# A change to a kernel

A Trainium2 kernel in raw Bass. Each change is traced through the code before it is run; then its result is given, and at the end why.

## The inputs

From the reference program:

~~~python
kernel_name = 'mk_gnn_preln_d4_gnn_r8_20fe96'
~~~

The reference program's inputs, by name, type and shape:

~~~text
x: float32 [6250, 128]
src: int32 [106250]
dst: int32 [106250]
L0_gnn_mlp_w1: float32 [256, 64]
L0_gnn_mlp_b1: float32 [64]
L0_gnn_mlp_w2: float32 [64, 1]
L0_gnn_mlp_b2: float32 [1]
L0_gnn_conv_w: float32 [128, 128]
L0_gnn_conv_b: float32 [128]
L1_gnn_W1: float32 [128, 256]
L1_gnn_b1: float32 [256]
L1_gnn_W2: float32 [256, 128]
L1_gnn_b2: float32 [128]
L2_gnn_Wm1: float32 [128, 256]
L2_gnn_bm1: float32 [256]
L2_gnn_Wm2: float32 [256, 128]
L2_gnn_bm2: float32 [128]
L2_gnn_Wn1: float32 [256, 256]
L2_gnn_bn1: float32 [256]
L2_gnn_Wn2: float32 [256, 128]
L2_gnn_bn2: float32 [128]
L3_gnn_W0: float32 [128, 128]
L3_gnn_b0: float32 [128]
L3_gnn_W1: float32 [128, 128]
L3_gnn_b1: float32 [128]
L3_gnn_W2: float32 [128, 128]
L3_gnn_b2: float32 [128]
~~~

## The kernel

This version passes the check below. Parts that the changes do not touch are left out, as marked.

~~~python
import concourse.bass as bass
from concourse import mybir
from contextlib import ExitStack
P = 128
N = 6250
E = 106250
D = 128
MH = 64
HID = 256
EPS = 1e-5
WIN_SHIFT = 7
NW = -(-N // P)
NB = NW
T = -(-E // P)
TC = -(-T // P)
TPAD = TC * P
STEPS = T + NW - 1
S = 4
# ... lines 19 to 30 left out
PARTS = 3
MB = 4
MC = -(-NW // MB)
STAT = ((0, 24), (24, NW))
X_PIECES = ((0, 12), (12, 24), (24, 36), (36, N // P))
# ... lines 36 to 57 left out
GROUP_OF = [next(g for g, (w0, w1) in enumerate(GROUP) if w0 <= w < w1) for w in range(DB)]
# ... lines 59 to 74 left out
for n, (w0, w1) in enumerate(SETS):
# ... lines 76 to 82 left out
DONE = [u for u, unit in enumerate(UNITS) if unit[4] in ("whole", "late")]
NUMBER = {u: k for k, u in enumerate(DONE)}
# ... lines 85 to 100 left out
for u, (q, w, c0, c1, kind) in enumerate(UNITS):
# ... lines 102 to 109 left out
for t, (u, c0, c1, n) in enumerate(SUBS):
    START.setdefault(u, t)
    END[u] = t
PIECE_LAST = {n: t for t, (u, c0, c1, n) in enumerate(SUBS) if n is not None}
# ... lines 114 to 128 left out
for k, u in enumerate(DONE):
# ... lines 130 to 161 left out
def after(eng, sem, value):
    if value > 0:
        eng.wait_ge(sem, value)
def pipeline(count, stages):
    for at in range(count + max(lag for lag, _ in stages)):
        for lag, stage in stages:
            if 0 <= at - lag < count:
                stage(at - lag)
def build(nc, a, out):
# ... lines 171 to 173 left out
    table = nc.dram_tensor("table", (NW * P, MH + D), f32, kind="Internal").ap()
# ... lines 175 to 177 left out
    edge_list = [nc.dram_tensor(n, (TPAD, P), i32, kind="Internal").ap() for n in ("src_list", "dst_list")]
# ... lines 179 to 181 left out
    with ExitStack() as ctx, ExitStack() as early:
        def sb(name, shape, dt=f32, at=ctx):
            return at.enter_context(nc.sbuf_tensor(name, shape, dt))
        def sem(name):
            return ctx.enter_context(nc.semaphore(name))
        acc = sb("acc", [P, NB, D])
        needed = sb("needed", [P, EARLIER], i32)
        scattering = sb("scattering", [P, KPAD + KPAD // 2])
        place = scattering[:, 0:KPAD].bitcast(i32)
        count16 = scattering[:, KPAD:].bitcast(f16)
        x_rows = scattering[:, 0:XR * WIDE * D].rearrange("p (r b d) -> p r b d", r=XR, b=WIDE)
        carry_of = sb("carry_of", [P, DB])
        dinv = sb("dinv", [P, 2, NB])
        ident = sb("ident", [P, P])
        stats = sb("stats", [P, MB, nc.vector.BN_STATS_DIM])
        moments = sb("moments", [P, MB, nc.vector.BN_AGGR_DIM])
        rstd = sb("rstd", [P, MB])
        group_iota = sb("group_iota", [P, WIDE * P], f16)
# ... lines 200 to 205 stand in the diff
        dst_rest = room[:, at:at + MB * MH].rearrange("p (b m) -> p b m", b=MB)
        at += MB * MH
        node_stats = room[:, at:at + NW * nc.vector.BN_STATS_DIM].rearrange("p (b c) -> p b c", b=NW)
        at += NW * nc.vector.BN_STATS_DIM
        node_moments = room[:, at:at + NW * nc.vector.BN_AGGR_DIM].rearrange("p (b c) -> p b c", b=NW)
        at += NW * nc.vector.BN_AGGR_DIM
        node_rstd = room[:, at:at + NW]
        at += NW
        shift = room[:, at:at + P]
        at += P
        upto = room[:, at:at + P // 2].bitcast(bf16)
        at += P // 2
        ones_b = room[:, at:at + P // 2].bitcast(bf16)
        at += P // 2
        corner = room[:, at:at + P]
        assert at + P <= DB * P // 2
# ... lines 222 to 234 left out
        w_mlp_cat = sb("w_mlp_cat", [P, 2 * MH], f32, early)
        b_mlp1 = sb("b_mlp1", [P, MH], f32, early)
        w_mlp2 = sb("w_mlp2", [P, MH], f32, early)
# ... lines 238 to 243 left out
        dst_mlp = sb("dst_mlp", [P, NB, PARTS, MH], bf16, early)
# ... lines 245 to 277 left out
        with ExitStack() as first:
            step_iota = sb("step_iota", [P, KPAD], f32, first)
            window_f = sb("window_f", [P, KPAD], f32, first)
            under_rows = sb("under_rows", [P, RING * S * (MH + D) - 2 * KPAD], f32, first)
# ... lines 282 to 297 left out
        with ExitStack() as turned:
            rows_0 = sb("rows_0", [P, RING, S, MH + D], f32, turned)
            onehot_b = sb("onehot_b", [P, HELD, S, P], bf16, turned)
            onehot_t = sb("onehot_t", [P, 2, S, P], bf16, turned)
            pre = sb("pre", [P, 2, S, MH], f32, turned)
            gelu = sb("gelu", [P, 2, S, MH], f32, turned)
            scaled = sb("scaled", [P, 2, S, MH], f32, turned)
# ... lines 305 to 320 left out
        rows_i = lists[:, :, :, :]
# ... lines 322 to 330 left out
        src_mlp = spot[:, REACHED:REACHED + NW * MH].rearrange("p (b m) -> p b m", b=NW)
        assert 3 * TC * P + TC * P // 2 <= REACHED and REACHED + NW * MH <= NB * D
        ps = ctx.enter_context(nc.psum_tensor("ps", [P, 4096], f32))
        BANK = 512
# ... lines 335 to 338 left out
        ps_mlp = ps[:, 4 * BANK:6 * BANK].rearrange("p (r s m) -> p r s m", r=2, m=MH)
        ps_deg = ps[:, 6 * BANK:6 * BANK + NW * (PARTS + 1)]
        ps_inv = ps[:, 4 * BANK:6 * BANK].rearrange("p (r n) -> p r n", r=2)[:, :, 0:S * DB].rearrange("p r (s c) -> p r s c", s=S)
        ps_node_t = ps[:, 0:2 * BANK].rearrange("p (r n) -> p r n", r=2)
        ps_node = ps[:, 2 * BANK:4 * BANK].rearrange("p (r b d) -> p r b d", r=2, b=MB)
# ... lines 344 to 362 left out
        GCN3C = dict(kind="last", conv=w_conv["L3_gnn_W2"], b=b_row["L3_gnn_b2"])
        LAYER = [GCN1, MESSAGE, UPDATE, GCN3A, GCN3B, GCN3C]
        pads_set = sem("pads_set")
        rows_in = sem("rows_in")
        lists_stored = sem("lists_stored")
        iotas = sem("iotas")
        prep = sem("prep")
        reached_set = sem("reached_set")
        tiles_counted = sem("tiles_counted")
        tile_of_set = sem("tile_of_set")
        steps_in = sem("steps_in")
        rows_set = sem("rows_set")
        edges_turned = sem("edges_turned")
        steps_set = sem("steps_set")
        x_in = [sem(f"x_in{k}") for k in range(2)]
        node_weights_in = sem("node_weights_in")
# ... lines 379 to 385 stand in the diff
        node_multiplied = sem("node_multiplied")
        first_parts = sem("first_parts")
        node_taken = sem("node_taken")
        src_mlp_set = sem("src_mlp_set")
        node_table_stored = sem("node_table_stored")
        conv_fed = sem("conv_fed")
        conv_scaled = sem("conv_scaled")
        conv_turned = sem("conv_turned")
        conv_turned_sb = sem("conv_turned_sb")
        conv_multiplied = sem("conv_multiplied")
        conv_taken = sem("conv_taken")
        conv_variances = sem("conv_variances")
        conv_roots = sem("conv_roots")
        conv_normed = sem("conv_normed")
        conv_first = sem("conv_first")
        conv_written = sem("conv_written")
        slotted = sem("slotted")
        cleared = sem("cleared")
        acc_set = sem("acc_set")
# ... lines 405 to 456 left out
        x_new = sem("x_new")
        merged = sem("merged")
        reduced = sem("reduced")
        neg_set = sem("neg_set")
        spare_set = sem("spare_set")
        sourced = sem("sourced")
        turned = sem("turned")
        turn_taken = sem("turn_taken")
        aux_set = sem("aux_set")
        other_set = sem("other_set")
        upped = sem("upped")
        hidden_set = sem("hidden_set")
        downed = sem("downed")
        d_taken = sem("d_taken")
        tabled = sem("tabled")
        d_var = sem("d_var")
# ... lines 473 to 479 stand in the diff
            return [(a, b) for a, b in ((c0, w), (w + 1, c1)) if a < b] if c0 <= w < c1 else [(c0, c1)]
        ZEROINGS = sum(len(zeroings(w, half)) for w in range(BLOCKS) for half in range(2)) + DB + 1
        block = ctx.enter_context(nc.Block())
        def node_blocks(i):
            return i * MB, min((i + 1) * MB, NW)
        def rows_gathered(eng, g):
            eng.wait_ge(gathered[g % RING], 16 * S * (g // RING + 1))
        def counted(g):
            return range(COLS * g // GROUPS, COLS * (g + 1) // GROUPS)
        def windows(g, engine):
            at = window_of[READ_FROM:READ_FROM + 1, bass.ds(g * S, S)]
            return nc.values_load_multi_w_load_instructions(
                at, engines=[engine], min_val=0, max_val=NW - 1,
                skip_runtime_bounds_check_because="a step's window is at most the last one, as the merge path has it")[1]
        SPARE_PIECES = {}
        for n, (u, c0, c1) in enumerate(PIECES):
# ... lines 496 to 527 left out
        def stored_parts(k):
            q, g, w0, w1, kind = place_of(k)
            return [(w0, w1 - 1, P), (w1 - 1, w1, N - (w1 - 1) * P)] if q == LAYERS - 1 and w1 == DB else [(w0, w1, P)]
        def kept_before(n):
            return 16 * sum(len(stored_parts(X_USES[m])) for m in range(n % XR, n, XR))
        @block.sync
        def _(sp):
            full = (TC - 1) * P
            rest_rows = E // P - full
            whole = N // P
            for e, name in enumerate(("src", "dst")):
                sp.dma_start(rows_i[:, e, 0:TC - 1, :],
                             a[name][0:full * P].rearrange("(c p j) -> p c j", p=P, j=P)).then_inc(rows_in, 16)
            sp.wait_ge(pads_set, 2)
            for e, name in enumerate(("src", "dst")):
                sp.dma_start(rows_i[0:rest_rows, e, TC - 1, :],
                             a[name][full * P:(full + rest_rows) * P].rearrange("(p j) -> p j", j=P)).then_inc(rows_in, 16)
# ... lines 545 to 556 stand in the diff
                sp.wait_ge(h_set, i + 1)
                sp.dma_start(to[:, :, MH:MH + D], h[:, b0:b1, :]).then_inc(node_table_stored, 16)
                sp.wait_ge(src_mlp_set, i + 1)
                sp.dma_start(to[:, :, 0:MH], src_mlp[:, b0:b1, :]).then_inc(node_table_stored, 16)
                if i == STEPS_READ:
                    sp.wait_ge(low_set, 1)
                    sp.dma_start(low_list.rearrange("(c p) j -> p c j", p=P), low_b[:, :, :]).then_inc(low_stored, 16)
            sp.wait_ge(zero_set, 2)
            for g in range(GROUPS):
                rows_gathered(sp, g)
                sp.dma_start(h_rows[g].rearrange("p (s d) -> p s d", s=S), rows_0[:, g % RING, :, MH:MH + D]).then_inc(rows_kept[g % RING], 16)
                sp.wait_ge(onehots, g + 1)
                sp.dma_start(onehot_list[g].rearrange("p (s e) -> p s e", s=S), onehot_b[:, g % HELD, :, :]).then_inc(onehot_kept[g % HELD], 16)
                w = g // 2
                if w < BLOCKS:
                    for c0, c1 in zeroings(w, g % 2):
                        sp.dma_start(adj_rows[w, :, c0 * P:c1 * P], zero16[:, 0:(c1 - c0) * P]).then_inc(zeroed, 16)
# ... lines 574 to 591 left out
            for i in range(MC):
                b0, b1 = node_blocks(i)
                sp.wait_ge(conv_taken, i + 1)
                sp.dma_start(x_list[b0 * P:b1 * P, :].rearrange("(b p) d -> p b d", p=P), x[:, b0:b1, :]).then_inc(x_stored, 16)
            for n, (u, c0, c1) in enumerate(PIECES):
# ... lines 597 to 614 left out
            sp.wait_ge(node_table_stored, 32 * MC)
            sp.wait_ge(low_stored, 16)
            sp.wait_ge(lists_stored, 32)
# ... lines 618 to 620 left out
        def _(pool):
# ... lines 622 to 631 left out
            nc.gpsimd.affine_select(out=ident[:, :], in_=ones[:, :], compare_op=ALU.is_equal, fill=0.0, base=0,
# ... lines 633 to 638 left out
            nc.gpsimd.tensor_copy(ident_b[:, :], ident[:, :]).then_inc(iotas, 1)
            nc.gpsimd.tensor_copy(window_iota_b[:, :], window_iota[:, :]).then_inc(iotas, 1)
            nc.gpsimd.affine_select(out=shift[:, :], in_=ident[:, :], compare_op=ALU.not_equal, fill=-1.0, base=1,
# ... lines 642 to 655 left out
            nc.gpsimd.tensor_copy(ident16[:, :], ident[:, :]).then_inc(zero_set, 1)
            nc.gpsimd.memset(zero16[:, :], 0.0).then_inc(zero_set, 1)
            pool.wait_ge(tile_of_set, 1)
            pool.wait_ge(lists_stored, 32)
            for e in range(2):
                for c in range(TC):
                    nc.gpsimd.indirect_dma_start(out=rows_s[:, e, c, :], out_offset=None, in_=edge_list[e][:, :],
# ... lines 663 to 678 left out
            pool.wait_ge(node_table_stored, 32 * MC)
# ... lines 680 to 704 left out
                                       ).then_inc(x_kept[n % XR], 16)
                    else:
                        pool.dma_start(to[b0 * P:b0 * P + some, :], x_rows[0:some, n % XR, b0 - w0, :]).then_inc(x_kept[n % XR], 16)
            for s in range(S):
                pool.wait_ge(scattered[s], 16 * SCATTERS)
            pool.wait_ge(x_stored, 16 * MC)
            pipeline(len(X_USES), [(0, load_x), (1, store_x)])
        @block.scalar
        def _(act):
            node_loads = [(w_mlp_cat[:, 0:MH], a["L0_gnn_mlp_w1"][0:D, :]), (w_mlp_cat[:, MH:2 * MH], a["L0_gnn_mlp_w1"][D:2 * D, :]),
                          (b_mlp1[:, :], a["L0_gnn_mlp_b1"].partition_broadcast(P)),
                          (w_mlp2[:, :], a["L0_gnn_mlp_w2"].rearrange("m o -> (m o)").partition_broadcast(P)),
                          (b_mlp2[:, :], a["L0_gnn_mlp_b2"].partition_broadcast(P))]
            for where, what in node_loads:
                act.dma_start(where, what).then_inc(node_weights_in, 16)
            loads = [(w[:, :], a[n][:, :]) for n, w in list(w_conv.items()) + list(w_up.items())]
# ... lines 721 to 745 stand in the diff
                nc.scalar.copy(onehot_t[:, g % 2], ps_onehot_t[:, g % 2]).then_inc(e_turned_sb, 1)
            def gelu_group(g):
                act.wait_ge(e_pre, g + 1)
                after(act, e_scaled, g - 1)
                nc.scalar.activation(gelu[:, g % 2], pre[:, g % 2], ACT.Gelu).then_inc(e_gelu, 1)
            def tanh_group(g):
                act.wait_ge(e_logit, g + 1)
# ... lines 753 to 759 stand in the diff
                    act.wait_ge(low_stored, 16)
                    act.wait_ge(zero_set, 2)
                if 0 <= g - CLEARING < NW:
                    nc.scalar.copy(acc[:, g - CLEARING, :], zero16[:, 0:D]).then_inc(cleared, 1)
            pipeline(GROUPS, [(1, copy_onehot), (3, tanh_group), (2, gelu_group), (0, clear_sums)])
            act.wait_ge(inverses, PARTS)
            nc.scalar.activation(dinv[:, :, :], dinv[:, :, :], ACT.Sqrt).then_inc(degree_roots, 1)
            def weigh(g):
                act.wait_ge(picked, g + 1)
                act.wait_ge(onehot_back[g % KEPT], 16 * (g // KEPT + 1))
                after(act, summed, GROUPS + g - SUMS + 1 if g >= SUMS else 0)
                for s in range(S):
                    last = nc.scalar.activation(onehot[:, g % SUMS, s, :], plain[:, g % KEPT, s, :], ACT.Copy, scale=norm[:, g % NORMS, s:s + 1])
                last.then_inc(onehots, 1)
# ... lines 774 to 779 stand in the diff
                for b in range(b0, b1):
                    last = nc.scalar.activation(node_pre[:, i % 2, b - b0, :], node_pre[:, i % 2, b - b0, :], ACT.Copy, scale=dinv[:, 0, b:b + 1])
                last.then_inc(conv_scaled, 1)
            def copy_sums(i):
                b0, b1 = node_blocks(i)
                act.wait_ge(conv_turned, i + 1)
                after(act, conv_multiplied, i - 1)
                nc.scalar.copy(node_t[:, i % 2, 0:(b1 - b0) * P], ps_node_t[:, i % 2, 0:(b1 - b0) * P]).then_inc(conv_turned_sb, 1)
            def take_roots(i):
                act.wait_ge(conv_variances, i + 1)
                nc.scalar.activation(rstd[:, :], rstd[:, :], ACT.Sqrt).then_inc(conv_roots, 1)
            def keep_norms(i):
                b0, b1 = node_blocks(i)
                act.wait_ge(conv_normed, i + 1)
                nc.scalar.activation(tab[0][:, b0:b1, 0, :], conv_norm[:, i % 2, 0:b1 - b0, :], ACT.Relu).then_inc(conv_first, 1)
            pipeline(MC, [(0, scale_sums), (3, keep_norms), (0, copy_sums), (2, take_roots)])
            roots = [0]
            def take_root():
                roots[0] += 1
                act.wait_ge(d_var, roots[0])
                nc.scalar.activation(rstd_d[:, :], rstd_d[:, :], ACT.Sqrt).then_inc(d_root, 1)
            def copy_aux(k):
# ... lines 802 to 810 left out
                if kind == "message":
                    nc.scalar.activation(to, of, ACT.Relu).then_inc(other_set, 1)
                    act.wait_ge(sourced, k - GS + 1)
                    nc.scalar.activation(acc[:, w0:w1, :], source[:, 0:w1 - w0, :], ACT.Relu).then_inc(acc_set, 1)
                else:
                    nc.scalar.copy(to, of).then_inc(other_set, 1)
            def relu_hidden(k):
# ... lines 818 to 820 left out
                for half in range(2):
                    last = nc.scalar.activation(hidden[:, half, 0:(w1 - w0) * P], ps_up[:, half, 0:(w1 - w0) * P], ACT.Relu,
                                                bias=LAYER[q]["up_b"][:, half:half + 1])
                last.then_inc(hidden_set, 1)
            def widen(t):
                if t < len(SUBS) and not BY_DVE[t]:
                    to, of = cast(act, t)
                    nc.scalar.copy(to, of).then_inc(cast_act, 1)
# ... lines 829 to 839 left out
                    if step == 2:
                        take_root()
        @block.tensor
        def _(pe):
            pe.wait_ge(iotas, 18)
            pe.wait_ge(reached_set, 1)
            for k0 in range(0, KPAD, KPAD // 2):
                for c in range(TC):
                    nc.tensor.matmul(ps_tile_halves[:, k0 // (KPAD // 2), :], ones_b, reached[:, c, k0:k0 + KPAD // 2],
                                     start=(c == 0), stop=(c == TC - 1))
            for k in range(TC):
                for c in range(TC):
                    last = nc.tensor.matmul(ps_tile_t[:, k:k + 1], reached[:, c, k * P:(k + 1) * P], ones_b[:, 0:1],
                                            start=(c == 0), stop=(c == TC - 1))
            last.then_inc(tiles_counted, 1)
            pe.wait_ge(in_sets_set, 1)
# ... lines 856 to 865 stand in the diff
                pe.wait_ge(node_turned_sb, i + 1)
                after(pe, node_taken, i - 1)
                after(pe, first_parts, i - 1)
                for b in range(b1 - b0):
                    last = nc.tensor.matmul(ps_node[:, i % 2, b, :], node_t[:, i % 2, b * P:(b + 1) * P], w_mlp_cat[:, :], start=True, stop=True)
                last.then_inc(node_multiplied, 1)
            def turn_steps(i):
                if i == STEPS_READ:
                    pe.wait_ge(rows_set, 1)
                    for e in range(2):
                        for c in range(TC):
# ... lines 877 to 883 stand in the diff
                for c in range(TC):
                    last = nc.tensor.transpose(ps_edges[:, e, c * P:(c + 1) * P], rows_n[:, e, c, :], ident[:, :])
            last.then_inc(nat_turned, 1)
            pe.wait_ge(nat_set, 1)
            ends = dst_nat[:, RUN_TILES - 1:RUN_TILES - 1 + RUN_TILES * SLOTS:RUN_TILES]
            for k in range(2):
                first, last = k * (KPAD // 2), (k + 1) * (KPAD // 2)
                off = 1 if k == 0 else 0
                if off:
                    nc.tensor.matmul(ps_changes[:, 0, 0:1], shift, dst_nat[:, 0:1], start=True, stop=True)
                nc.tensor.matmul(ps_changes[:, k, off:], shift, dst_nat[:, first + off:last], start=True, stop=False)
                nc.tensor.matmul(ps_changes[:, k, off:], corner, dst_nat[:, first + off - 1:last - 1], start=False, stop=True)
            nc.tensor.matmul(ps_carry_b, ident[:, P - 1:P].to_broadcast([P, P]), ends, start=True, stop=True)
            nc.tensor.matmul(ps_carry_p[0:SLOTS, :], ends, ident[:, P - 1:P], start=True, stop=True).then_inc(nat_changes, 1)
            pe.wait_ge(changed_set, 1)
            pe.wait_ge(zero_set, 2)
# ... lines 900 to 908 left out
            pe.wait_ge(first_parts, MC)
            pe.wait_ge(node_taken, MC)
            batches = [0]
            def spread_keys(g):
                while batches[0] * KEY_BATCH < min(COLS, COLS * (g + 2) // GROUPS):
# ... lines 914 to 916 left out
                    for i in range(KEY_BATCH):
                        t = b * KEY_BATCH + i
                        last = nc.tensor.transpose(ps_key[b % KEY_RING][:, i, :], key[:, t:t + 1].to_broadcast([P, P]), ident[:, :])
# ... lines 920 to 927 left out
            def dst_half(g):
# ... lines 929 to 931 left out
                for s in range(S):
                    for part in range(PARTS):
                        last = nc.tensor.matmul(ps_mlp[:, g % 2, s, :], onehot_t[:, g % 2, s, :],
                                                dst_mlp[:, bass.ds(window[s], 1), part, :].rearrange("p o m -> p (o m)"),
                                                start=(part == 0), stop=(part == PARTS - 1))
                last.then_inc(e_dst, 1)
            def add_no_degrees(begin):
                nc.tensor.matmul(ps_deg, zero16[:, 0:P].bitcast(bf16), zero16[:, 0:NW * (PARTS + 1)].bitcast(bf16),
# ... lines 940 to 944 left out
                    last = nc.tensor.matmul(ps_deg[:, bass.ds(window[s] * (PARTS + 1), PARTS + 1)], onehot_b[:, g % HELD, s, :],
                                            weight_parts[:, g % 2, s, :], start=False, stop=False)
                last.then_inc(summed, 1)
            def spread_inverses(g):
                pe.wait_ge(low_turned, g + 1)
                after(pe, picked, g - 1)
                for s in range(S):
                    for part in range(PARTS):
                        last = nc.tensor.matmul(ps_inv[:, g % 2, s, :], low_t[:, g % 2, s, :], inv_parts[:, part, :],
                                                start=part == 0, stop=part == PARTS - 1)
                last.then_inc(spread, 1)
            def sum_rows(g):
                pe.wait_ge(onehots, GROUPS + g + 1)
                after(pe, added, (g - SUMS + 1) * S)
                pe.wait_ge(rows_back[g % RING], 16 * (g // RING + 1))
                for s in range(S):
# ... lines 961 to 967 stand in the diff
            pipeline(GROUPS, [(4, sum_degrees), (1, dst_half), (0, spread_keys), (0, turn_onehots)])
            add_no_degrees(False)
# ... lines 970 to 975 stand in the diff
                after(pe, conv_turned_sb, i - 1)
                for b in range(b1 - b0):
                    last = nc.tensor.transpose(ps_node_t[:, i % 2, b * P:(b + 1) * P], node_pre[:, i % 2, b, :], ident[:, :])
                last.then_inc(conv_turned, 1)
            def multiply_sums(i):
                b0, b1 = node_blocks(i)
                pe.wait_ge(conv_turned_sb, i + 1)
                after(pe, conv_taken, i - 1)
                for b in range(b1 - b0):
                    nc.tensor.matmul(ps_node[:, i % 2, b, :], ident[:, :], b_row["L0_gnn_conv_b"][:, :], start=True, stop=False)
                    last = nc.tensor.matmul(ps_node[:, i % 2, b, :], node_t[:, i % 2, b * P:(b + 1) * P], w_conv["L0_gnn_conv_w"][:, :],
                                            start=False, stop=True)
                last.then_inc(conv_multiplied, 1)
            pipeline(MC, [(0, turn_sums), (1, multiply_sums)])
            seen = [0]
            def add_sources(t):
# ... lines 992 to 1036 left out
            def turn_sum(k):
# ... lines 1038 to 1040 left out
                for b in range(w1 - w0):
                    last = nc.tensor.transpose(ps_turn[:, b, :], source_t[:, b * P:(b + 1) * P], ident[:, :])
                last.then_inc(turned, 1)
            def set_aux(k):
# ... lines 1045 to 1050 left out
                for w in range(w0, w1):
                    of = {"gcn1": dinv[:, 1, w:w + 1].to_broadcast([P, P]), "message": source[:, w - w0, :], "update": acc[:, w, :]}[kind]
                    last = nc.tensor.transpose(ps_aux[:, w - w0, :], of, ident[:, :])
# ... lines 1054 to 1106 left out
        def _(dve):
# ... lines 1108 to 1112 left out
            nc.vector.memset(rows_i[:, 0, TC - 1, :], 0).then_inc(pads_set, 1)
            nc.vector.memset(rows_i[:, 1, TC - 1, :], FAR).then_inc(pads_set, 1)
# ... lines 1115 to 1119 left out
            dve.wait_ge(rows_in, 16 * 6)
            link(nc.vector.tensor_scalar(last_window_i[:, :], rows_i[:, 1, :, P - 1], WIN_SHIFT, None, ALU.arith_shift_right))
            link(nc.vector.tensor_copy(last_window[:, :], last_window_i[:, :]))
            dve.wait_ge(iotas, 18)
            link(nc.vector.scalar_tensor_tensor(last_step[:, :], last_window[:, :], float(NW - 1), tile_iota[:, :],
                                                ALU.min, ALU.add))
            for c in range(TC):
                last = nc.vector.tensor_scalar(reached[:, c, :], step_iota[:, :], last_step[:, c:c + 1], None, ALU.is_gt)
            last.then_inc(reached_set, 1)
            for n in range(EARLIER):
                last = nc.vector.tensor_scalar(in_sets[:, n, :], last_window[:, :], float(SETS[n][1]), None, ALU.is_lt)
            link(last)
            nc.vector.tensor_reduce(in_sets_p[:, :], in_sets[:, :, :], AX.X, ALU.add).then_inc(in_sets_set, 1)
            def node_stats_of(n):
                for b in range(*STAT[n]):
                    last = nc.vector.bn_stats(node_stats[:, b, :], x[:, b, :])
                link(last)
                for b in range(*STAT[n]):
                    last = nc.vector.bn_aggr(node_moments[:, b, :], node_stats[:, b, :])
                link(last)
                b0, b1 = STAT[n]
                nc.vector.tensor_scalar(node_rstd[:, b0:b1], node_moments[:, b0:b1, 1], EPS, None, ALU.add).then_inc(variances, 1)
            def invert_roots(n):
# ... lines 1143 to 1155 stand in the diff
            dve.wait_ge(needed_counted, 1)
            link(nc.vector.tensor_copy(needed[:, :], ps_needed))
            link(nc.vector.tensor_scalar(needed[:, :], needed[:, :], BATCH_SHIFT, None, ALU.arith_shift_right))
# ... lines 1159 to 1172 stand in the diff
                nc.vector.tensor_tensor(src_mlp[:, b0:b1, :], ps_node[:, i % 2, 0:b1 - b0, 0:MH],
                                        b_mlp1[:, :].unsqueeze(1).to_broadcast([P, b1 - b0, MH]), ALU.add).then_inc(src_mlp_set, 1)
            def split_nodes(i):
                b0, b1 = node_blocks(i)
                rest = dst_rest[:, 0:b1 - b0, :]
                dve.wait_ge(first_parts, i + 1)
                nc.vector.tensor_tensor(rest, ps_node[:, i % 2, 0:b1 - b0, MH:2 * MH], dst_mlp[:, b0:b1, 0, :], ALU.subtract).then_inc(node_taken, 1)
                dve.wait_ge(node_taken, i + 1)
                link(nc.vector.tensor_copy(dst_mlp[:, b0:b1, 1, :], rest))
                link(nc.vector.tensor_tensor(dst_mlp[:, b0:b1, 2, :], rest, dst_mlp[:, b0:b1, 1, :], ALU.subtract))
            def read_steps(i):
                if i == STEPS_READ:
                    dve.wait_ge(steps_in, 16 * 2 * TC)
                    link(nc.vector.tensor_scalar(low_i[:, :, :], rows_s[:, 0, :, :], P - 1, None, ALU.bitwise_and))
                    nc.vector.tensor_copy(low_b[:, :, :], low_i[:, :, :]).then_inc(low_set, 1)
                    nc.vector.tensor_copy(rows_f, rows_s).then_inc(rows_set, 1)
            def take_steps(i):
                if i == STEPS_READ:
                    dve.wait_ge(edges_turned, 1)
                    link(nc.vector.tensor_copy(src_of[:, :], ps_edges[:, 0, :]))
# ... lines 1193 to 1199 stand in the diff
            link(nc.vector.tensor_scalar(half_b2[:, :], b_mlp2[:, :], 0.5, None, ALU.mult))
            dve.wait_ge(nat_turned, 1)
            nc.vector.tensor_copy(key[:, :], ps_edges[:, 0, :])
            nc.vector.tensor_copy(dst_nat[:, :], ps_edges[:, 1, :]).then_inc(nat_set, 1)
            dve.wait_ge(nat_changes, 1)
            nc.vector.tensor_scalar(changed[:, :].rearrange("p (h k) -> p h k", h=2), ps_changes, 0.0, None,
                                    ALU.not_equal).then_inc(changed_set, 1)
            of_runs = dst_nat[:, RUN_TILES:COLS].rearrange("p (n t) -> p n t", t=RUN_TILES)
            in_runs = carried[:, :].rearrange("p (n t) -> p n t", t=RUN_TILES)
            nc.vector.tensor_copy(carry_p[0:SLOTS, :], ps_carry_p[0:SLOTS, :])
            nc.vector.tensor_tensor(in_runs, of_runs, ps_carry_b.unsqueeze(2).to_broadcast([P, SLOTS, RUN_TILES]), ALU.is_equal)
            link(nc.vector.tensor_scalar(late[:, :], ps_carry_b, float(P * SETS[0][1]), None, ALU.is_ge))
            for n in range(1, EARLIER):
                link(nc.vector.scalar_tensor_tensor(late[:, :], ps_carry_b, float(P * SETS[n][1]), late[:, :], ALU.is_ge, ALU.add))
            link(nc.vector.scalar_tensor_tensor(spare_row[:, :, :], late[:, :].unsqueeze(2).to_broadcast([P, SLOTS, RUN_TILES]), float(P),
                                                spare_row[:, :, :], ALU.mult, ALU.add))
            link(nc.vector.tensor_tensor(spare_row[:, :, :], spare_row[:, :, :], of_runs, ALU.subtract))
            link(nc.vector.tensor_tensor(spare_row[:, :, :], spare_row[:, :, :], in_runs, ALU.mult))
# ... lines 1218 to 1240 left out
            nc.vector.scalar_tensor_tensor(by_half, ps_runs, float(1 << ROW_BITS), by_half, ALU.mult, ALU.add).then_inc(keys_set, 1)
            due = [0]
            def compare():
# ... lines 1244 to 1250 left out
                nc.vector.scalar_tensor_tensor(same[r % 2][:, 0:1, :], ps_key[t // KEY_BATCH % KEY_RING][:, t % KEY_BATCH:t % KEY_BATCH + 1, :], key[:, t:t + 1],
                                               first_weight[:, CROSS - 1:CROSS, :], ALU.is_equal, ALU.mult,
# ... lines 1253 to 1259 left out
            def dedupe(b):
                of, at = count[:, b % 2], place[:, b * BATCH:(b + 1) * BATCH]
                dve.wait_ge(compared, BATCH * (b + 1))
                nc.vector.tensor_scalar(keep[:, :], of, float(NOT_FIRST), -1.0, ALU.is_lt, ALU.mult)
                nc.vector.scalar_tensor_tensor(dumped[:, :], of, float(NOT_FIRST), dump_f[:, :], ALU.is_ge, ALU.mult)
# ... lines 1265 to 1277 left out
            def add_halves(g):
# ... lines 1279 to 1281 left out
                nc.vector.tensor_tensor(pre[:, g % 2], ps_mlp[:, g % 2, 0:S, :], rows_0[:, g % RING, :, 0:MH], ALU.add).then_inc(e_pre, 1)
            def reduce_logits(g):
                dve.wait_ge(e_gelu, g + 1)
                nc.vector.tensor_tensor(scaled[:, g % 2], gelu[:, g % 2], w_mlp2[:, :].unsqueeze(1).to_broadcast([P, S, MH]),
                                        ALU.mult).then_inc(e_scaled, 1)
# ... lines 1287 to 1289 left out
            def write_weights(g):
                dve.wait_ge(e_tanh, g + 1)
                now, left, split = new_weight[:, g % 2], rest[:, g % 2], weight_parts[:, g % 2]
                nc.vector.tensor_scalar(now, tanh_half[:, g % 2], 0.5, 0.5, ALU.mult, ALU.add).then_inc(splitting, 1)
# ... lines 1294 to 1300 left out
                nc.vector.tensor_tensor(left, now, split[:, :, 0], ALU.subtract).then_inc(splitting, 1)
# ... lines 1302 to 1306 left out
                nc.vector.tensor_tensor(split[:, :, 2], left, split[:, :, 1], ALU.subtract).then_inc(e_weight, 1)
            pipeline(GROUPS, [(4, write_weights), (3, reduce_logits), (2, add_halves), (0, write_onehots)])
            dedupe(COLS // BATCH - 1)
            dve.wait_ge(degrees_set, 2)
            link(nc.vector.tensor_copy(deg[:, 0:NW, :], ps_deg.rearrange("p (w c) -> p w c", w=NW)))
# ... lines 1312 to 1320 left out
            nc.vector.tensor_tensor(dinv[:, :, :], dinv[:, :, :], deg_ok[:, :, :], ALU.mult).then_inc(inverses, 1)
            dve.wait_ge(inverses, PARTS + 2)
            link(nc.vector.tensor_copy(inv_parts[:, 0, :], dinv[:, 0, 0:DB]))
            link(nc.vector.tensor_tensor(inv_left[:, :], dinv[:, 0, 0:DB], inv_parts[:, 0, :], ALU.subtract))
            link(nc.vector.tensor_copy(inv_parts[:, 1, :], inv_left[:, :]))
            nc.vector.tensor_tensor(inv_parts[:, 2, :], inv_left[:, :], inv_parts[:, 1, :], ALU.subtract).then_inc(inverses, 1)
            nc.vector.tensor_scalar(carry_of[0:SLOTS, :], chunk_iota[0:SLOTS, 0, :], -float(P), carry_p[0:SLOTS, 0:1], ALU.mult, ALU.add)
            link(nc.vector.tensor_tensor(h[:, 0:NW, :], h[:, 0:NW, :], dinv[:, 0, 0:NW].unsqueeze(2).to_broadcast([P, NW, D]), ALU.mult))
# ... lines 1329 to 1333 left out
            def pick(g):
                j = g % 2
                dve.wait_ge(spread, g + 1)
                for s in range(S):
                    k = g * S + s
                    last = nc.vector.scalar_tensor_tensor(inv_all[:, s, :], chunk_iota[:, 0, :], chunk_of[:, k:k + 1],
                                                          ps_inv[:, j, s, :], ALU.is_equal, ALU.mult,
# ... lines 1341 to 1344 left out
                nc.vector.tensor_tensor(norm[:, g % NORMS, :], inv_src[:, j, :], weight[:, g * S:(g + 1) * S], ALU.mult).then_inc(picked, 1)
# ... lines 1346 to 1351 left out
            dve.wait_ge(cleared, NW)
# ... lines 1353 to 1361 left out
            def add_sums(i):
                b0, b1 = node_blocks(i)
                after(dve, conv_turned, i - 1)
                nc.vector.tensor_tensor(node_pre[:, i % 2, 0:b1 - b0, :], acc[:, b0:b1, :], h[:, b0:b1, :], ALU.add).then_inc(conv_fed, 1)
            def add_result(i):
                b0, b1 = node_blocks(i)
                dve.wait_ge(conv_multiplied, i + 1)
                nc.vector.tensor_tensor(x[:, b0:b1, :], x[:, b0:b1, :], ps_node[:, i % 2, 0:b1 - b0, :], ALU.add).then_inc(conv_taken, 1)
# ... lines 1370 to 1377 left out
            def norm_result(i):
                b0, b1 = node_blocks(i)
                dve.wait_ge(conv_roots, i + 1)
                link(nc.vector.reciprocal(rstd[:, :], rstd[:, :]))
                link(nc.vector.tensor_tensor(rstd[:, 0:b1 - b0], rstd[:, 0:b1 - b0], dinv[:, 1, b0:b1], ALU.mult))
                for b in range(b0, b1):
                    last = nc.vector.tensor_scalar(conv_norm[:, i % 2, b - b0, :], x[:, b, :], moments[:, b - b0, 0:1], rstd[:, b - b0:b - b0 + 1],
                                                   ALU.subtract, ALU.mult)
                last.then_inc(conv_normed, 1)
                dve.wait_ge(conv_normed, i + 1)
            def split_result(i):
                b0, b1 = node_blocks(i)
                dve.wait_ge(conv_first, i + 1)
                nc.vector.scalar_tensor_tensor(tab[0][:, b0:b1, 1, :], conv_norm[:, i % 2, 0:b1 - b0, :], 0.0, tab[0][:, b0:b1, 0, :],
                                               ALU.max, ALU.subtract).then_inc(conv_written, 1)
            pipeline(MC, [(4, split_result), (0, add_sums), (3, norm_result), (2, add_result)])
            dve.wait_ge(conv_written, MC)
# ... lines 1395 to 1397 left out
            nc.vector.tensor_scalar(neg_ident[:, :], ident[:, :], -1.0, None, ALU.mult).then_inc(neg_set, 1)
# ... lines 1399 to 1406 left out
            def normalize(at, into, many):
# ... lines 1408 to 1410 left out
                for b in range(many):
                    last = nc.vector.tensor_scalar(into[:, b, :], at[:, b, :], moments_d[:, b, 0:1], rstd_d[:, b:b + 1], ALU.subtract, ALU.mult)
# ... lines 1413 to 1417 left out
            def split(table, hi, lo, signal):
                link(nc.vector.tensor_copy(hi, table))
                nc.vector.tensor_tensor(lo, table, hi, ALU.subtract).then_inc(signal, 1)
# ... lines 1421 to 1452 left out
            def take_sums(k):
# ... lines 1454 to 1459 left out
                if kind == "gcn1":
                    dve.wait_ge(other_set, k + 1)
                    nc.vector.tensor_tensor(to, of, other_t[:, 0:n], ALU.mult).then_inc(reduced, 1)
# ... lines 1463 to 1470 left out
            def take_turned(k):
# ... lines 1472 to 1476 left out
                nc.vector.tensor_tensor(at, ps_turn[:, 0:many, :], inverses_of(w0, w1), ALU.mult).then_inc(turn_taken, 1)
# ... lines 1478 to 1486 left out
            def take_down(k, step):
# ... lines 1488 to 1502 left out
                if kind == "gcn1" and step == 0:
                    taken(nc.vector.tensor_tensor(at, of, inv, ALU.mult))
# ... lines 1505 to 1514 left out
                elif kind == "update" and step == 2:
                    normalize(x_at(k), work, many).then_inc(x_new, 1)
                    dve.wait_ge(x_new, k - 2 * GS + 1)
                    link(nc.vector.scalar_tensor_tensor(at, at, 0.0, inv, ALU.max, ALU.mult))
                elif kind == "gcn3" and step == 0:
                    taken(nc.vector.tensor_tensor(at, of, inv, ALU.mult))
                    link(nc.vector.tensor_tensor(at, at, LAYER[q]["b"][:, :].unsqueeze(1).to_broadcast([P, many, D]), ALU.add))
                    link(nc.vector.scalar_tensor_tensor(at, at, 0.0, inv, ALU.max, ALU.mult))
                elif kind == "last":
                    x_now = x_at(k)
                    taken(nc.vector.tensor_tensor(at, of, inv, ALU.mult))
                    link(nc.vector.tensor_tensor(at, at, LAYER[q]["b"][:, :].unsqueeze(1).to_broadcast([P, many, D]), ALU.add))
                    nc.vector.tensor_tensor(x_now, x_now, at, ALU.add).then_inc(x_new, 1)
                else:
                    if k == 0:
                        dve.wait_ge(x_stored, 16 * MC)
# ... lines 1531 to 1578 left out
~~~

## The check

Each version is built for the chip and then run in the instruction-level simulator with its race detector on. The run must end, and the outputs must be finite and agree with the reference within bounds. A version can fail by a data race, a semaphore race, a deadlock, NaN or inf, wrong values, a read of memory that it has not written, or a refusal by the build. The simulator fills memory that was never written with NaN and refuses most reads of bytes that still belong to an earlier tile. The race detector takes semaphore waits and drains, with what follows from them, as order. Queue order serves between TensorE's matmuls and transposes, except in the row-tile case below; on another engine it does not order a compute instruction's write after an earlier compute instruction's read, whatever the distance. It also counts as data races, when nothing orders them, two engines on one PSUM bank and 32-partition quadrant, reads included; two matmuls from different row tiles of one tiling mode into one bank and quadrant; and two Pool instructions in which different Q7 cores both read or both write the same 16 partitions, the cores being counted from each operand's start partition. A wait on an engine's compute instruction covers its earlier compute instructions. Most reads of SBUF or PSUM bytes last written under another tensor's name are refused, padding included.

## Change 1, to the kernel above

~~~diff
--- before.py
+++ after.py
@@ -200,6 +200,7 @@
         spare_sum = sb("spare_sum", [P, DB, P], f16)
         room = spare_sum[:, :, :].rearrange("p c j -> p (c j)").bitcast(f32)
         node_pre = room[:, 0:2 * MB * D].rearrange("p (r b d) -> p r b d", r=2, b=MB)
+        node_shift = room[:, 0:NW]
         node_t = room[:, 2 * MB * D:4 * MB * D].rearrange("p (r n) -> p r n", r=2)
         conv_norm = room[:, 4 * MB * D:6 * MB * D].rearrange("p (r b d) -> p r b d", r=2, b=MB)
         at = 4 * MB * D
@@ -379,7 +380,7 @@
         weights_in = sem("weights_in")
         variances = sem("variances")
         roots_set = sem("roots_set")
-        node_fed = sem("node_fed")
+        node_scaled = sem("node_scaled")
         h_set = sem("h_set")
         node_turned = sem("node_turned")
         node_turned_sb = sem("node_turned_sb")
@@ -473,7 +474,8 @@
         d_root = sem("d_root")
         NODE_LOADS = 5
         LOADS = len(w_conv) + len(w_up) + len(w_down) + 1 + len(b_row) + 2 * len(b_col)
-        STEPS_READ = 8
+        STEPS_READ = 6
+        ROOTS_AT = 3
         CLEARING = 20
         def zeroings(w, half):
             c0, c1 = (0, ZERO_C) if half == 0 else (ZERO_C, DB)
@@ -545,12 +547,13 @@
                 sp.dma_start(rows_i[rest_rows:rest_rows + 1, e, TC - 1, 0:E % P],
                              a[name][(full + rest_rows) * P:E].rearrange("(p j) -> p j", p=1)).then_inc(rows_in, 16)
             for k, (b0, b1) in enumerate(X_PIECES):
+                if k == len(X_PIECES) // 2:
+                    sp.wait_ge(rows_in, 16 * 6)
+                    for e in range(2):
+                        sp.dma_start(edge_list[e].rearrange("(c p) j -> p c j", p=P), rows_i[:, e, :, :]).then_inc(lists_stored, 16)
                 sp.dma_start(x[:, b0:b1, :], a["x"][b0 * P:b1 * P, :].rearrange("(b p) d -> p b d", p=P)).then_inc(x_in[k // 2], 16)
             sp.wait_ge(pads_set, 3)
             sp.dma_start(x[0:N % P, whole, :], a["x"][whole * P:N, :]).then_inc(x_in[-1], 16)
-            sp.wait_ge(rows_in, 16 * 6)
-            for e in range(2):
-                sp.dma_start(edge_list[e].rearrange("(c p) j -> p c j", p=P), rows_i[:, e, :, :]).then_inc(lists_stored, 16)
             for i in range(MC):
                 b0, b1 = node_blocks(i)
                 to = table[b0 * P:b1 * P, :].rearrange("(b p) d -> p b d", p=P)
@@ -721,25 +724,32 @@
             loads += [(w[:, :, :], a[n].rearrange("(h p) d -> p h d", p=P)) for n, w in list(w_down.items()) + [("L2_gnn_Wn1", w_up2)]]
             loads += [(b[:, :], a[n].partition_broadcast(P)) for n, b in b_row.items()]
             loads += [(b[:, k:k + 1], a[n][k * P:(k + 1) * P].rearrange("(p o) -> p o", o=1)) for n, b in b_col.items() for k in range(2)]
+            def take_node_roots(n):
+                b0, b1 = STAT[n]
+                act.wait_ge(variances, n + 1)
+                nc.scalar.activation(node_rstd[:, b0:b1], node_rstd[:, b0:b1], ACT.Sqrt).then_inc(roots_set, 1)
+            def take_later_roots(i):
+                if i == ROOTS_AT:
+                    take_node_roots(1)
+            def norm_nodes(i):
+                b0, b1 = node_blocks(i)
+                act.wait_ge(node_scaled, 1 if b1 <= STAT[0][1] else 2)
+                for b in range(b0, b1):
+                    last = nc.scalar.activation(h[:, b, :], x[:, b, :], ACT.Relu, bias=node_shift[:, b:b + 1], scale=node_rstd[:, b:b + 1])
+                last.then_inc(h_set, 1)
+            def copy_nodes(i):
+                b0, b1 = node_blocks(i)
+                act.wait_ge(node_turned, i + 1)
+                after(act, node_multiplied, i - 1)
+                nc.scalar.copy(node_t[:, i % 2, 0:(b1 - b0) * P], ps_node_t[:, i % 2, 0:(b1 - b0) * P]).then_inc(node_turned_sb, 1)
+            def take_first_part(i):
+                b0, b1 = node_blocks(i)
+                act.wait_ge(src_mlp_set, i + 1)
+                nc.scalar.copy(dst_mlp[:, b0:b1, 0, :], ps_node[:, i % 2, 0:b1 - b0, MH:2 * MH]).then_inc(first_parts, 1)
+            take_node_roots(0)
+            pipeline(MC, [(0, take_later_roots), (3, take_first_part), (0, norm_nodes), (1, copy_nodes)])
             for where, what in loads:
                 act.dma_start(where, what).then_inc(weights_in, 16)
-            for n, (b0, b1) in enumerate(STAT):
-                act.wait_ge(variances, n + 1)
-                nc.scalar.activation(node_rstd[:, b0:b1], node_rstd[:, b0:b1], ACT.Sqrt).then_inc(roots_set, 1)
-            def relu_nodes(i):
-                b0, b1 = node_blocks(i)
-                act.wait_ge(node_fed, i + 1)
-                nc.scalar.activation(h[:, b0:b1, :], node_pre[:, i % 2, 0:b1 - b0, :], ACT.Relu).then_inc(h_set, 1)
-            def copy_nodes(i):
-                b0, b1 = node_blocks(i)
-                act.wait_ge(node_turned, i + 1)
-                after(act, node_multiplied, i - 1)
-                nc.scalar.activation(node_t[:, i % 2, 0:(b1 - b0) * P], ps_node_t[:, i % 2, 0:(b1 - b0) * P], ACT.Relu).then_inc(node_turned_sb, 1)
-            def take_first_part(i):
-                b0, b1 = node_blocks(i)
-                act.wait_ge(src_mlp_set, i + 1)
-                nc.scalar.copy(dst_mlp[:, b0:b1, 0, :], ps_node[:, i % 2, 0:b1 - b0, MH:2 * MH]).then_inc(first_parts, 1)
-            pipeline(MC, [(2, take_first_part), (0, relu_nodes), (0, copy_nodes)])
             def copy_onehot(g):
                 act.wait_ge(e_turned, g + 1)
                 after(act, e_dst, g - 1)
@@ -753,7 +763,6 @@
                 after(act, e_weight, g - 1)
                 nc.scalar.activation(tanh_half[:, g % 2], logit[:, g % 2], ACT.Tanh, bias=half_b2[:, 0:1],
                                      scale=0.5).then_inc(e_tanh, 1)
-            act.wait_ge(weights_in, 16 * LOADS)
             act.wait_ge(steps_set, 1)
             def clear_sums(g):
                 if g == CLEARING:
@@ -774,6 +783,7 @@
             act.wait_ge(inverses, PARTS + 3)
             for g in range(GROUPS):
                 weigh(g)
+            act.wait_ge(weights_in, 16 * LOADS)
             def scale_sums(i):
                 b0, b1 = node_blocks(i)
                 act.wait_ge(conv_fed, i + 1)
@@ -856,10 +866,10 @@
             nc.tensor.matmul(ps_needed, ones[:, :], in_sets_p[:, :], start=True, stop=True).then_inc(needed_counted, 1)
             def turn_nodes(i):
                 b0, b1 = node_blocks(i)
-                pe.wait_ge(node_fed, i + 1)
+                pe.wait_ge(h_set, i + 1)
                 after(pe, node_turned_sb, i - 1)
                 for b in range(b1 - b0):
-                    last = nc.tensor.transpose(ps_node_t[:, i % 2, b * P:(b + 1) * P], node_pre[:, i % 2, b, :], ident[:, :])
+                    last = nc.tensor.transpose(ps_node_t[:, i % 2, b * P:(b + 1) * P], h[:, b0 + b, :], ident[:, :])
                 last.then_inc(node_turned, 1)
             def multiply_nodes(i):
                 b0, b1 = node_blocks(i)
@@ -877,7 +887,7 @@
                             last = nc.tensor.transpose(ps_edges[:, e, c * P:(c + 1) * P], rows_f[:, e, c, :], ident[:, :])
                     last.then_inc(edges_turned, 1)
             pe.wait_ge(node_weights_in, 16 * NODE_LOADS)
-            pipeline(MC, [(0, turn_nodes), (1, multiply_nodes), (1, turn_steps)])
+            pipeline(MC, [(0, turn_nodes), (1, multiply_nodes), (2, turn_steps)])
             pe.wait_ge(rows_set, 2)
             pe.wait_ge(steps_set, 1)
             for e in range(2):
@@ -961,7 +971,6 @@
                     last = nc.tensor.matmul(products[:, g % SUMS, s, :], onehot[:, g % SUMS, s, :], rows[:, g % RING, s, :],
                                             start=True, stop=True)
                 last.then_inc(summed, 1)
-            pe.wait_ge(weights_in, 16 * LOADS)
             pe.wait_ge(zero_set, 2)
             add_no_degrees(True)
             pe.wait_ge(degrees_set, 1)
@@ -970,6 +979,7 @@
             pe.wait_ge(inverses, PARTS + 3)
             pipeline(GROUPS, [(0, spread_inverses), (2, sum_rows)])
             pe.wait_ge(added, GROUPS * S)
+            pe.wait_ge(weights_in, 16 * LOADS)
             def turn_sums(i):
                 b0, b1 = node_blocks(i)
                 pe.wait_ge(conv_scaled, i + 1)
@@ -1143,13 +1153,15 @@
                 b0, b1 = STAT[n]
                 dve.wait_ge(roots_set, n + 1)
                 link(nc.vector.reciprocal(node_rstd[:, b0:b1], node_rstd[:, b0:b1]))
+                nc.vector.scalar_tensor_tensor(node_shift[:, b0:b1], node_moments[:, b0:b1, 0], -1.0, node_rstd[:, b0:b1], ALU.mult, ALU.mult
+                                               ).then_inc(node_scaled, 1)
             dve.wait_ge(x_in[0], 32)
             node_stats_of(0)
             dve.wait_ge(tiles_counted, 1)
             nc.vector.tensor_copy(tile_of[:, :], ps_tile_t).then_inc(tile_of_set, 1)
+            invert_roots(0)
             dve.wait_ge(x_in[1], 48)
             node_stats_of(1)
-            invert_roots(0)
             link(nc.vector.tensor_tensor(window_f[:, :].rearrange("p (h k) -> p h k", h=2),
                                          step_iota[:, :].rearrange("p (h k) -> p h k", h=2), ps_tile_halves, ALU.subtract))
             nc.vector.tensor_copy(window_of[:, :], window_f[:, :])
@@ -1159,14 +1171,6 @@
             link(nc.vector.tensor_scalar(needed[:, :], needed[:, :], float(16 * RUN_TILES), float(16 * RUN_TILES), ALU.mult, ALU.add))
             nc.vector.tensor_scalar(needed[:, :], needed[:, :], 16 * SCATTERS, None, ALU.min).then_inc(needed_set, 1)
             invert_roots(1)
-            def norm_nodes(i):
-                b0, b1 = node_blocks(i)
-                after(dve, node_turned, i - 1)
-                after(dve, h_set, i - 1)
-                for b in range(b0, b1):
-                    last = nc.vector.tensor_scalar(node_pre[:, i % 2, b - b0, :], x[:, b, :], node_moments[:, b, 0:1], node_rstd[:, b:b + 1],
-                                                   ALU.subtract, ALU.mult)
-                last.then_inc(node_fed, 1)
             def take_src(i):
                 b0, b1 = node_blocks(i)
                 dve.wait_ge(node_multiplied, i + 1)
@@ -1193,7 +1197,7 @@
                     nc.vector.scalar_tensor_tensor(local_dst[:, :], window_f[:, :], -float(P), ps_edges[:, 1, :],
                                                    ALU.mult, ALU.add).then_inc(steps_set, 1)
             dve.wait_ge(node_weights_in, 16 * NODE_LOADS)
-            pipeline(MC, [(2, take_src), (0, norm_nodes), (0, read_steps), (2, split_nodes), (3, take_steps)])
+            pipeline(MC, [(0, take_src), (0, read_steps), (0, split_nodes), (3, take_steps)])
             nc.vector.tensor_copy(rows_n, rows_i).then_inc(rows_set, 1)
             link(nc.vector.tensor_scalar(place_n[:, :], src_of[:, :], WIN_SHIFT, None, ALU.arith_shift_right))
             nc.vector.tensor_copy(chunk_of[:, :], place_n[:, :])
~~~

### Trace

1. Hunks in order.
   - `node_shift = room[:, 0:NW]`, a view over the start of `node_pre`.
   - `node_fed` becomes `node_scaled`.
   - `STEPS_READ` goes 8 to 6, and `ROOTS_AT = 3` is new.
   - SP: the edge-list stores move before x piece 2.
   - ACT: `loads` move after the node pipeline. `norm_nodes` moves to ACT and writes `h`. Roots are split in two. `copy_nodes` becomes a plain copy at lag 1.
   - ACT and PE: the `weights_in` waits move later.
   - PE: `turn_nodes` reads `h` after `h_set`, and `turn_steps` goes to lag 2.
   - DVE: `invert_roots` also writes `node_shift`, `invert_roots(0)` is earlier, `norm_nodes` is gone, and the pipeline lags become 0, 0, 0, 3.

2. Sizes: NW = 49 and MC = 13. Block 5 is 20..24, block 6 is 24..28, block 12 is 48..49. `STAT` is (0,24), (24,49). No allocation grows, since `node_shift` is a view of `spare_sum`.

3. Is the new bias right and written before use? DVE: `node_stats_of(n)` links its moments, then increments `variances`. ACT takes the root and increments `roots_set`. DVE links the reciprocal, then writes `-mean * rstd` and increments `node_scaled`. ACT computes relu(rstd*x - mean*rstd), which equals the old relu((x-mean)*rstd). The Trainium skill's ScalarE page says scale and bias may be per-partition pointer operands applied before the function, so `[P,1]` fp32 columns are legal. The DVE instruction has two SBUF inputs on the same start partition. Blocks 0..5 wait `node_scaled` 1 and blocks 6..12 wait 2, matching the columns.

4. Is x landed for ACT? `node_scaled` 1 follows `dve.wait_ge(x_in[0], 32)`, which is pieces 0 and 1, blocks 0..24. `node_scaled` 2 follows `x_in[1]` at 48, which is pieces 2, 3 and the tail. The tail's rows 106..127 were already read by `bn_stats` over x. Closed by the chain through DVE.

5. Does anything overwrite `node_shift` early? `node_pre`'s former early writer is deleted. The remaining printed writer is `add_sums`, after `dve.wait_ge(cleared, NW)`. ACT increments `cleared` after its whole node pipeline, and a wait on a compute instruction covers that engine's earlier compute instructions. `node_t` starts at 1024, past column 48. Closed.

6. SP order: `rows_in` has 2+2+2 DMAs = 96, all issued before x piece 0, so the wait inside the loop at k=2 can be met. The DVE pads it needs were set before DVE's own `rows_in` wait. `x_in[0]` needs only pieces 0 and 1. `lists_stored` still ends at 32, ahead of Pool's wait. No cycle.

7. Start-up deadlock question: DVE's `invert_roots(1)` waits `roots_set` 2, and ACT gives that only at trip 3.
   - ACT trip 0: norm 0. Trip 1: norm 1, then copy 0 (`node_turned` 1). Trip 2: norm 2, then copy 1 (`node_turned` 2).
   - PE trip 0: turn 0 on `h_set` 1. Trip 1: turn 1, then multiply 0 on `node_turned_sb` 1. Nothing from the DVE pipeline is needed.
   - ACT trip 3: `take_later_roots(3)` waits `variances` 2 and comes first in the list, before `take_first_part(0)`, which needs `src_mlp_set` 1.
   - DVE then passes `invert_roots(1)` and reaches `take_src(0)`. `needed_counted` comes from PE before its pipeline. Closed by the stage order.

8. Steady state, ACT trip 7. First part 4 needs `src_mlp_set` 5, from multiply 4 at PE trip 5, which needs copy 4 (ACT trip 5) and `node_taken` 3. The latter is split 2, which needs first part 2 at ACT trip 5. Norm 7 waits `node_scaled` 2. Copy 6 needs turn 6, PE trip 6, after `h_set` 7 from ACT trip 6. All are earlier. Last: trip 15 does first part 12 alone, after multiply 12 at PE trip 13. Block 12 has one window everywhere.

9. Slot reuse. `node_t`: copy i waits `node_multiplied` i-1, so multiply i-2 is done. `ps_node_t` (banks 0, 1): turn i waits `node_turned_sb` i-1. `ps_node` (banks 2, 3): multiply i waits `node_taken` i-1 and `first_parts` i-1. Within one slot, take_src, first part and split are serialised by `src_mlp_set` and `first_parts`. No engine pair meets in one of these banks.

10. `STEPS_READ` = 6. DVE trip 6 does take_src 6 (multiply 6, PE trip 7), then `read_steps` waits `steps_in`, and sets `rows_set` 1. PE trip 8 does turn 8, multiply 7 (`node_taken` 6, DVE trip 5), then `turn_steps(6)`. DVE trip 9 first needs multiply 9, PE trip 10, past the turned steps, then takes them. PE trip 10 needs `node_taken` 8 only. SP at i=6 waits `low_set` after `src_mlp_set` 7, both from DVE trip 6. Pool's gathers need `tile_of_set` and `lists_stored`, both earlier. No cycle.

11. Does the removal of DVE's `h_set` and `node_turned` waits leave `h` open to the later in-place `h * dinv`? `take_src` waits `node_multiplied` 13, which covers PE's transposes and through them ACT's writes. SP's DMA reads of `h` end in `node_table_stored`, which Pool awaits before the row gathers feeding `add_halves`. The exact gather lines are left out, but that use follows the table. Ordered.

12. Moved `weights_in` waits: the node matmuls use `w_mlp_cat`, guarded by `node_weights_in`. `half_b2` uses `b_mlp2`, also a node load. The first printed consumers of `w_conv` and `b_row` are in `multiply_sums`, after PE's new wait. Later DVE readers follow PE's products. ACT's `up_b` follows its own wait. Closed for printed readers.

13. A lost order: the old `turn_nodes(0)` waited `node_fed`, which DVE raised after reading `ps_tile_halves` and `ps_needed`. Now `h_set` 1 depends only on `node_scaled` 1, before both reads. Can PE's early writes to banks 0..3, or ACT's reads of 0 and 1, meet those DVE reads? Only if those views lie in banks 0..3. Their definitions are among the left-out lines, so nothing printed places them there. `ps_tile_t` is read before `invert_roots(0)` and stays ordered. `ps_edges` is written only after `rows_set`, past these reads.

14. ACT also writes `h` and `node_t` earlier than before. `node_t` sits in room columns 1024..2047, with no other early user printed. `h`'s allocation is left out, and no printed line aliases it.

15. Weighing: arithmetic, waits, slots and the trip order all close. The riskiest new access is ACT's read of `node_shift` and x in `norm_nodes`, closed by `act.wait_ge(node_scaled, 1 if b1 <= STAT[0][1] else 2)`. The residual doubt is the bank of `ps_tile_halves` and `ps_needed`, which would be a data race. The printed lines forecast a pass.

Verdict before the run: it passes the check (chance of passing: 73 in 100).

### Result

The version passed the check. It also gave the right result on a Trainium2 chip.

## Why change 1 passed

A near version failed with a data race:

~~~text
PsumBankConflict: PSUM bank conflict (core 0): DVE READ(ps) and the earlier Activation READ(ps) both use PSUM bank 2, partitions 0-31, and nothing orders them: the earlier instruction is Activation instruction #34 and engine DVE is only synchronized with Activation instructions through #28.
Prior Instruction I-11725 : ACT TensorCopy wait:S[node_multiplied]>=3 out=[dt.bfloat16@dst_mlp_set+1536:[[9408, 128], [192, 4], [1, 64]]] in=[dt.float32@ps_set+1088:[[4096, 128], [128, 4], [1, 64]]]  update:S[first_parts]++1
[cut]
~~~

From that version to this one:

~~~diff
--- before.py
+++ after.py
@@ -476,5 +476,5 @@
         LOADS = len(w_conv) + len(w_up) + len(w_down) + 1 + len(b_row) + 2 * len(b_col)
         STEPS_READ = 6
-        ROOTS_AT = 4
+        ROOTS_AT = 3
         CLEARING = 20
         def zeroings(w, half):
@@ -745,8 +745,8 @@
             def take_first_part(i):
                 b0, b1 = node_blocks(i)
-                act.wait_ge(node_multiplied, i + 1)
+                act.wait_ge(src_mlp_set, i + 1)
                 nc.scalar.copy(dst_mlp[:, b0:b1, 0, :], ps_node[:, i % 2, 0:b1 - b0, MH:2 * MH]).then_inc(first_parts, 1)
             take_node_roots(0)
-            pipeline(MC, [(3, take_first_part), (0, take_later_roots), (0, norm_nodes), (1, copy_nodes)])
+            pipeline(MC, [(0, take_later_roots), (3, take_first_part), (0, norm_nodes), (1, copy_nodes)])
             for where, what in loads:
                 act.dma_start(where, what).then_inc(weights_in, 16)
~~~

The riskiest place is `take_first_part` against `take_src`: ScalarE and VectorE both read block i's `ps_node` slot, bank 2 or 3, from different columns. `act.wait_ge(src_mlp_set, i + 1)` makes ACT wait until DVE's read has ended. `split_nodes` then waits `first_parts`.

The near version waited `node_multiplied`, as `take_src` does, so nothing ordered the two reads. The message names ACT's side: `wait:S[node_multiplied]>=3`, so i = 2, `ps_set+1088`, bank 2. The DVE read is likely `take_src(2)`, since `split_nodes(2)` waits `first_parts`.

Blocks 0 and 1 escaped there. With ROOTS_AT = 4 and the root listed after `take_first_part`, DVE passed `invert_roots(1)` only after ACT's first parts 0 and 1. Counting the five `node_loads`, that root is ACT #28 and first part 2 is #34, the two numbers in the message.

The rule comes from the message and the Trainium skill's PSUM page: two engines on one bank and quadrant collide, reads included, whatever the columns.

The root had to move too. With the `src_mlp_set` wait, first part 0 at trip 3 needs DVE past `invert_roots(1)`, so a root at trip 4 would deadlock (not run).

The trace in hindsight. Step 9 decided it ("serialised by `src_mlp_set` and `first_parts`"), with step 7 closing the start-up cycle.

Step 5 is false: "The remaining printed writer is `add_sums`". `scale_sums` on ACT also writes `node_pre`, in place. It follows `conv_fed`, raised by `add_sums`, so the closure stands.

Step 10 is false: "needs `node_taken` 8 only". PE trip 10 also waits `h_set` 11, `node_turned_sb` 9 and 10 and `first_parts` 8; all are met earlier.

Steps 11, 13 and 14 rested on left-out lines. The pass shows that the check found no conflict for `ps_tile_halves`, `ps_needed` or `h`; their places remain unprinted.

To carry over. When ScalarE and VectorE both read one matmul result in PSUM, check that one waits on the other's read and not only on the matmul. When such a wait is added in a software pipeline, check that the other engine can reach its read without a later stage of the waiting engine.
